# A change to a kernel

A Trainium2 kernel in Tile for eight cores. Each change is traced through the code before it is run; then its result is given, and at the end why.

## The reference

~~~python
import numpy as np
import jax
import jax.numpy as jnp
def _softmax(x, axis=-1):
    return jax.nn.softmax(x, axis=axis)
def _gelu(x):
    return jax.nn.gelu(x, approximate=True)
def _silu(x):
    return jax.nn.silu(x)
def _sigmoid(x):
    return jax.nn.sigmoid(x)
def _layernorm(x, axis=-1, eps=1e-05):
    m = jnp.mean(x, axis=axis, keepdims=True)
    v = jnp.var(x, axis=axis, keepdims=True)
    return (x - m) / jnp.sqrt(v + eps)
def _scatter_add(tgt, idx, src, axis=0):
    return tgt.at[idx].add(src)
def _segment_sum(src, seg, n):
    return jax.ops.segment_sum(src, seg, n)
kernel_name = 'mk_prb_d1_jaxref_r4_c99b77'
def setup_float32(seed: int=0):
    np.random.seed(seed)
    _w = jnp.asarray
    def _L0_attn_setup():
        import jax, jax.numpy as jnp
        import numpy as np
        HIDDEN = 256
        HEADS = 16
        HEAD_DIM = HIDDEN // HEADS
        SCALE = HEAD_DIM ** (-0.5)
        key = jax.random.key(0)
        ks = jax.random.split(key, 9)
        init = 1.0 / np.sqrt(HIDDEN)
        hidden_states = jax.random.normal(ks[0], (8, 256, HIDDEN), dtype=jnp.float32)
        def lin(k):
            kw, kb = jax.random.split(k)
            W = jax.random.uniform(kw, (HIDDEN, HIDDEN), jnp.float32, -init, init)
            b = jax.random.uniform(kb, (HIDDEN,), jnp.float32, -init, init)
            return (W, b)
        Wq, bq = lin(ks[1])
        Wk, bk = lin(ks[2])
        Wv, bv = lin(ks[3])
        Wo, bo = lin(ks[4])
        return {'hidden_states': hidden_states, 'Wq': Wq, 'bq': bq, 'Wk': Wk, 'bk': bk, 'Wv': Wv, 'bv': bv, 'Wo': Wo, 'bo': bo}
    _L0_attn_in = _L0_attn_setup()
    def _L0_ffn_setup():
        import jax, jax.numpy as jnp
        import numpy as np
        N_EXPERTS = 16
        TOPK = 2
        CAPACITY_FACTOR = 1.0
        EPS_GATE = 1e-06
        LN_EPS = 1e-05
        key = jax.random.key(0)
        ks = jax.random.split(key, 8)
        B, S, D, F, E = (4, 512, 256, 1024, N_EXPERTS)
        Fp = F // E
        s = 0.02
        return {'x': jax.random.normal(ks[0], (B, S, D), dtype=jnp.float32), 'wg': s * jax.random.normal(ks[1], (D, E), dtype=jnp.float32), 'bg': jnp.zeros((E,), dtype=jnp.float32), 'w1': s * jax.random.normal(ks[2], (E, D, Fp), dtype=jnp.float32), 'b1': jnp.zeros((E, Fp), dtype=jnp.float32), 'w2': s * jax.random.normal(ks[3], (E, Fp, D), dtype=jnp.float32), 'b2': jnp.zeros((E, D), dtype=jnp.float32), 'gamma': jnp.ones((D,), dtype=jnp.float32), 'beta': jnp.zeros((D,), dtype=jnp.float32)}
    _L0_ffn_in = _L0_ffn_setup()
    _d = {'L0_attn_hidden_states': _L0_attn_in['hidden_states'], 'L0_attn_Wq': _L0_attn_in['Wq'], 'L0_attn_bq': _L0_attn_in['bq'], 'L0_attn_Wk': _L0_attn_in['Wk'], 'L0_attn_bk': _L0_attn_in['bk'], 'L0_attn_Wv': _L0_attn_in['Wv'], 'L0_attn_bv': _L0_attn_in['bv'], 'L0_attn_Wo': _L0_attn_in['Wo'], 'L0_attn_bo': _L0_attn_in['bo'], 'L0_ffn_wg': _L0_ffn_in['wg'], 'L0_ffn_bg': _L0_ffn_in['bg'], 'L0_ffn_w1': _L0_ffn_in['w1'], 'L0_ffn_b1': _L0_ffn_in['b1'], 'L0_ffn_w2': _L0_ffn_in['w2'], 'L0_ffn_b2': _L0_ffn_in['b2'], 'L0_ffn_gamma': _L0_ffn_in['gamma'], 'L0_ffn_beta': _L0_ffn_in['beta']}
    _x0 = _d['L0_attn_hidden_states']
    _d['L0_attn_hidden_states'] = jax.random.normal(jax.random.fold_in(jax.random.key(0), 1), (4, 2048, 256), dtype=_x0.dtype)
    del _x0
    return _d
def reference_float32(L0_attn_hidden_states, L0_attn_Wq, L0_attn_bq, L0_attn_Wk, L0_attn_bk, L0_attn_Wv, L0_attn_bv, L0_attn_Wo, L0_attn_bo, L0_ffn_wg, L0_ffn_bg, L0_ffn_w1, L0_ffn_b1, L0_ffn_w2, L0_ffn_b2, L0_ffn_gamma, L0_ffn_beta):
    def _L0_attn_ref(hidden_states, Wq, bq, Wk, bk, Wv, bv, Wo, bo):
        import jax, jax.numpy as jnp
        import numpy as np
        HIDDEN = 256
        HEADS = 16
        HEAD_DIM = HIDDEN // HEADS
        SCALE = HEAD_DIM ** (-0.5)
        b, s, d = hidden_states.shape
        q = (hidden_states @ Wq.T + bq).reshape(b, s, HEADS, HEAD_DIM)
        k = (hidden_states @ Wk.T + bk).reshape(b, s, HEADS, HEAD_DIM)
        v = (hidden_states @ Wv.T + bv).reshape(b, s, HEADS, HEAD_DIM)
        q = q * SCALE
        scores = jnp.einsum('bqhd,bkhd->bhqk', q, k)
        probs = jax.nn.softmax(scores.astype(jnp.float32), axis=-1).astype(scores.dtype)
        out = jnp.einsum('bhqk,bkhd->bqhd', probs, v).reshape(b, s, d)
        return out @ Wo.T + bo
    def _L0_ffn_ref(x, wg, bg, w1, b1, w2, b2, gamma, beta):
        import jax, jax.numpy as jnp
        import numpy as np
        N_EXPERTS = 16
        TOPK = 2
        CAPACITY_FACTOR = 1.0
        EPS_GATE = 1e-06
        LN_EPS = 1e-05
        B, S, D = x.shape
        E = wg.shape[1]
        capacity = int(CAPACITY_FACTOR * B)
        scores = jax.nn.softmax(x @ wg + bg, axis=-1)
        _, top_i = jax.lax.top_k(scores, TOPK)
        mask = jax.nn.one_hot(top_i, E, dtype=scores.dtype).sum(-2)
        masked = scores * mask
        denom = masked.sum(0, keepdims=True) + EPS_GATE
        route = masked / denom * capacity
        route_e = jnp.transpose(route, (2, 0, 1))
        max_len = S // 2
        _, seq_ids = jax.lax.top_k(route_e, max_len)
        seq_ids = jnp.sort(seq_ids, axis=-1)
        b_idx = jnp.arange(B)[None, :, None]
        xg = x[b_idx, seq_ids]
        h = jnp.einsum('ebld,edf->eblf', xg, w1) + b1[:, None, None, :]
        h = jax.nn.gelu(h, approximate=False)
        out = jnp.einsum('eblf,efd->ebld', h, w2) + b2[:, None, None, :]
        outs = jnp.zeros_like(x).at[b_idx, seq_ids].add(out)
        z = x + outs
        mu = z.mean(-1, keepdims=True)
        var = ((z - mu) ** 2).mean(-1, keepdims=True)
        return (z - mu) / jnp.sqrt(var + LN_EPS) * gamma + beta
    x = L0_attn_hidden_states
    xn = _layernorm(x, axis=-1)
    x = x + _L0_attn_ref(xn, L0_attn_Wq, L0_attn_bq, L0_attn_Wk, L0_attn_bk, L0_attn_Wv, L0_attn_bv, L0_attn_Wo, L0_attn_bo) + _L0_ffn_ref(xn, L0_ffn_wg, L0_ffn_bg, L0_ffn_w1, L0_ffn_b1, L0_ffn_w2, L0_ffn_b2, L0_ffn_gamma, L0_ffn_beta)
    return x
_drawn_inputs = setup_float32
def setup_float32(seed=0):
    import zlib
    import numpy as np
    out = dict(_drawn_inputs(seed))
    spreads = {'L0_ffn_bg': (0.0, 0.757),
     'L0_ffn_b1': (0.0, 2.0),
     'L0_ffn_b2': (0.0, 0.321),
     'L0_ffn_gamma': (1.0, 0.6),
     'L0_ffn_beta': (0.0, 0.8)}
    factors = {'L0_attn_Wq': 8.0,
     'L0_attn_bq': 8.0,
     'L0_attn_Wk': 8.0,
     'L0_attn_bk': 64.0,
     'L0_attn_Wv': 8.0,
     'L0_attn_bv': 5.15,
     'L0_attn_Wo': 4.423,
     'L0_attn_bo': 17.111,
     'L0_ffn_wg': 4.862,
     'L0_ffn_w1': 7.169,
     'L0_ffn_w2': 3.164}
    for name, (base, spread) in spreads.items():
        noise = np.random.default_rng([zlib.crc32(name.encode()), seed]).standard_normal(out[name].shape)
        drawn = base * np.exp(spread * noise) if base else spread * noise
        out[name] = jnp.asarray(drawn.astype(out[name].dtype))
    for name, factor in factors.items():
        out[name] = (out[name] * factor).astype(out[name].dtype)
    return out
def setup_inputs():
    return {k: jnp.asarray(v).astype(jnp.bfloat16) for k, v in setup_float32(0).items()}
def reference(**inputs):
    out = reference_float32(**{k: v.astype(jnp.float32) for k, v in inputs.items()})
    return jax.tree.map(lambda v: v.astype(jnp.bfloat16), out)
~~~

## The kernel

This version passes the check below.

~~~python
import numpy as np
import ml_dtypes
import concourse.bass as bass
from concourse import mybir
BF = mybir.dt.bfloat16
F32 = mybir.dt.float32
F32R = mybir.dt.float32r
I32 = mybir.dt.int32
A = mybir.ActivationFunctionType
OP = mybir.AluOpType
AX = mybir.AxisListType
ET = mybir.EngineType
ALPHA = 3.6
L_LO, L_HI = 1e-30, 1e30
QBS = [(0, 512, range(4)), (512, 256, range(4)), (768, 256, (0, 1)), (768, 128, (2, 3)), (896, 128, (2, 3))]
WIDTH = 1536
def input_shard_spec():
    return {"L0_attn_hidden_states": (("core_a", "core_b"), None, None)}
def _table():
    r = np.arange(128)
    ident = np.eye(128)
    blk = (r[:, None] // 32 == r[None, :] // 32)
    cmask = (r[None, :] == 32 * (r[:, None] // 32) + 16)
    g16 = (r[:, None] % 16 == r[None, :] % 16)
    tri = r[:, None] < r[None, :]
    col16 = (r % 32 == 16)[:, None]
    return np.concatenate([ident, blk, cmask, col16, g16, tri], axis=1).astype(ml_dtypes.bfloat16)
def kernel(tc, ins, outs):
    from contextlib import ExitStack
    with ExitStack() as st:
        st.enter_context(tc.manual_schedule(engines={ET.PE, ET.Activation, ET.DVE, ET.Pool}))
        _body(tc, ins, outs, st)
def _body(tc, ins, outs, st):
    from contextlib import ExitStack
    nc = tc.nc
    names = ["hidden_states", "Wq", "bq", "Wk", "bk", "Wv", "bv", "Wo", "bo"]
    x, Wq, bq, Wk, bk, Wv, bv, Wo, bo = [ins["L0_attn_" + n] for n in names]
    wg, bg, w1, b1, w2, b2, gamma, beta = [
        ins["L0_ffn_" + n] for n in ["wg", "bg", "w1", "b1", "w2", "b2", "gamma", "beta"]]
    out = outs[0]
    GROUPS = [list(range(8))]
    V, S, G, P, Y = nc.vector, nc.scalar, nc.gpsimd, nc.tensor, nc.sync
    tab = nc.inline_tensor(_table(), name="const_tab")
    halves = nc.inline_tensor(np.repeat(np.arange(8) % 2, 128).reshape(8, 128, 1).astype(np.float32), name="half_tab")
    cp = st.enter_context(tc.tile_pool(name="const", bufs=1))
    pm = st.enter_context(tc.psum_pool(name="pm", bufs=1, reuse_waits="tile"))
    qtmp = st.enter_context(tc.tile_pool(name="qtmp", bufs=2, reuse_waits="tile"))
    ph = st.enter_context(tc.tile_pool(name="phase", bufs=1, reuse_waits="tile"))
    pre = ExitStack()
    wp = pre.enter_context(tc.tile_pool(name="wp", bufs=1))
    cols = [0]
    def mm(o, l, r, start, stop, **k):
        cols[0] += r.free_size() * r.partition_size() // 128
        P.matmul(o, lhsT=l, rhs=r, start=start, stop=stop, **k)
    def tr(o, i, idn):
        cols[0] += 128
        P.transpose(o, i, idn)
    pid = nc.sync.partition_id()
    half = nc.sync.snap(pid % 2)
    other = nc.sync.snap(1 - half)
    x_sb = cp.tile([128, 2, 8, 256], BF, name="x_sb")
    xs = x_sb[:].rearrange("p o t d -> p (o t) d")
    xv = x.rearrange("b (h p t) d -> (b h) p t d", h=2, p=128)
    def xload(o, t0):
        hv = half if o == 0 else other
        Y.dma_start(out=x_sb[:, o, t0:t0 + 4], in_=xv[bass.ds(hv, 1)][:, :, t0:t0 + 4, :].rearrange("o p t d -> p (o t) d"))
    consts = cp.tile([128, 641], BF, name="consts")
    wn = {nm: (cp if nm == "o" else wp).tile([128, 2, 256], BF, name="wn_" + nm) for nm in "kqvo"}
    def wload(nm, w, eng):
        eng.dma_start(out=wn[nm][:], in_=w.rearrange("(c p) d -> p c d", p=128))
    w1_bf = wp.tile([128, 2, 16, 64], BF, name="w1_bf")
    S.dma_start(out=consts[:, 0:385], in_=tab[:, 0:385])
    xload(0, 0)
    wload("k", Wk, S)
    wload("q", Wq, S)
    xload(0, 4)
    rows = wp.tile([1, 512], BF, name="rows")
    Y.dma_start(out=rows[:, 0:256], in_=bq.rearrange("(o n) -> o n", o=1))
    wload("v", Wv, Y)
    b1_row = wp.tile([1, 1024], BF, name="b1_row")
    for c in range(2):
        Y.dma_start(out=w1_bf[:, c], in_=w1[:, c * 128:(c + 1) * 128, :].rearrange("e p f -> p e f"))
    xload(1, 0)
    xload(1, 4)
    Y.dma_start(out=b1_row[:], in_=b1.rearrange("(o e) f -> o (e f)", o=1))
    wload("o", Wo, Y)
    Y.dma_start(out=consts[:, 385:641], in_=tab[:, 385:641])
    h_sb = cp.tile([128, 1], F32, name="h_sb")
    Y.dma_start(out=h_sb[:], in_=halves[bass.ds(pid, 1)].rearrange("o p k -> p (o k)"))
    wg_sb = cp.tile([128, 2, 16], BF, name="wg_sb")
    Y.dma_start(out=wg_sb[:], in_=wg.rearrange("(c p) e -> p c e", p=128))
    bv_row = cp.tile([1, 256], BF, name="bv_row")
    Y.dma_start(out=bv_row[:], in_=bv.rearrange("(o n) -> o n", o=1))
    def bcast(ap1d, n, name):
        t = cp.tile([128, n], BF, name=name)
        Y.dma_start(out=t[:], in_=ap1d[:].partition_broadcast(128))
        return t
    bg_b = bcast(bg, 16, "bg_b")
    w2_sb = cp.tile([128, 8, 256], BF, name="w2_sb")
    Y.dma_start(out=w2_sb[:], in_=w2.rearrange("(c two) f d -> (two f) c d", two=2))
    b2_sb = cp.tile([16, 256], BF, name="b2_sb")
    Y.dma_start(out=b2_sb[:], in_=b2[:, :])
    bo_b = bcast(bo, 256, "bo_b")
    ga_b = bcast(gamma, 256, "ga_b")
    be_b = bcast(beta, 256, "be_b")
    ident, blk, cmask = consts[:, 0:128], consts[:, 128:256], consts[:, 256:384]
    g16, tri = consts[:, 385:513], consts[:, 513:641]
    WkT = cp.tile([128, 2, 4, 4, 32], F32R, name="WkT", tag="WkT")
    WqT = cp.tile([128, 2, 4, 4, 32], F32R, name="WqT", tag="WqT")
    WvT = cp.tile([128, 2, 256], F32R, name="WvT")
    WoT = cp.tile([128, 2, 256], BF, name="WoT")
    xn = cp.tile([128, 8, 256], F32R, name="xn")
    xnT = cp.tile([128, 2, 2048], F32R, name="xnT", tag="big")
    v_aug = cp.tile([128, 16, 16, 32], BF, name="v_aug")
    k_aug = [cp.tile([128, 2048], F32R, name=f"k_aug{g}") for g in range(4)]
    q_aug = [cp.tile([128, 1024], F32R, name=f"q_aug{g}") for g in range(4)]
    hT = cp.tile([128, 8, 1024], BF, name="hT")
    kap = cp.tile([128, 4], F32, name="kap")
    bd = cp.tile([128, 4, 128], BF, name="bd")
    cb = cp.tile([128, 4], F32, name="cb")
    bq_pad = cp.tile([128, 4], F32, name="bq_pad")
    b1_sb = cp.tile([128, 8], F32, name="b1_sb")
    col16 = cp.tile([128, 1], F32, name="col16")
    identr = cp.tile([128, 128], F32R, name="identr")
    identf = cp.tile([128, 128], F32, name="identf")
    st6 = cp.tile([128, 16, 6], F32, name="st6")
    mv = cp.tile([128, 16, 2], F32, name="mv")
    rstd = cp.tile([128, 16], F32, name="rstd")
    nmr = cp.tile([128, 16], F32, name="nmr")
    eps = cp.tile([128, 1], F32, name="eps")
    mhalf = cp.tile([128, 4], F32, name="mhalf")
    okall = cp.tile([128, 8, 16], F32, name="okall")
    V.memset(okall[:], 1.0)
    okl = cp.tile([128, 5], F32, name="okl")
    lcp = cp.tile([128, 8, 16], F32, name="lcp")
    w1_sb = wp.tile([128, 2, 1024], F32R, name="w1_sb")
    sq = wp.tile([128, 2, 2, 512], BF, name="sq")
    onec = wp.tile([128, 1], BF, name="onec")
    def misc(dt=F32, n=512):
        return pm.tile([128, n], dt, name="mi", tag="mi")
    def bank2():
        return pm.tile([128, 512], F32, name="av", tag="av")
    def kproj_mm(g, tch, ps):
        for c in range(2):
            mm(ps, WkT[:, c, g].rearrange("p h i -> p (h i)"), xnT[:, c, tch * 512:(tch + 1) * 512], c == 0, c == 1)
    def kproj_ev(g, tch, ps):
        V.tensor_scalar(k_aug[g][:, tch * 512:(tch + 1) * 512], ps, col16[:, 0:1], None, OP.add)
    def qproj_a(g, qh, ps):
        for c in range(2):
            mm(ps, WqT[:, c, g].rearrange("p h i -> p (h i)"), xnT[:, c, qh * 512:(qh + 1) * 512], c == 0, c == 1)
        qs = qproj_ev(g, ps)
        return qs, square(qs)
    def qproj_ev(g, ps):
        qs = qtmp.tile([128, 512], F32, name="qs")
        V.tensor_scalar(qs[:], ps, bq_pad[:, g:g + 1], 0.25, OP.add, OP.mult)
        return qs
    def square(qs):
        q2 = qtmp.tile([128, 512], BF, name="q2")
        V.tensor_tensor(q2[:], qs[:], qs[:], OP.mult)
        return q2
    def qproj_b(g, qh, qs, q2, cps):
        mm(cps, bd[:, g, :], q2[:], True, True)
        V.scalar_tensor_tensor(q_aug[g][:, qh * 512:(qh + 1) * 512], cps, cb[:, g:g + 1], qs[:], OP.add, OP.add)
    with tc.psum_pool(name="pp", bufs=3, reuse_waits="tile") as pp:
        def duo(dt=F32):
            return pp.tile([128, 1024 if dt != BF else 2048], dt, name="duo", tag="duo")
        V.memset(eps[:], 1e-5)
        warm = wp.tile([128, 1], F32, name="warm")
        S.activation(warm[:], eps[:], A.Sqrt)
        zero = wp.tile([128, 512], BF, name="zero")
        V.memset(zero[:], 0.0)
        V.memset(WkT[:].bitcast(F32), 0.0)
        V.memset(WqT[:].bitcast(F32), 0.0)
        V.memset(onec[:], 1.0)
        V.memset(mhalf[:], -0.5)
        phalf = wp.tile([128, 4], F32, name="phalf")
        V.memset(phalf[:], 0.5)
        bqp = wp.tile([1, 4, 4, 32], BF, name="bqp")
        V.memset(bqp[:], 0.0)
        G.memset(v_aug[:, 0:2, :, 16:32], 1.0)
        G.memset(sq[:], 0.0)
        V.tensor_copy(identr[:], ident)
        V.tensor_copy(col16[:], consts[:, 384:385])
        def warmup(n, ps=None):
            ps = ps or misc()
            for _ in range(n):
                mm(ps[:, 0:512], zero[:, 0:128], zero[:], True, True)
        def aggr(t):
            V.bn_aggr(mv[:, t, :], st6[:, t, :])
        def stats(t0, n):
            for t in range(t0, t0 + n):
                V.bn_stats(st6[:, t, :], xs[:, t, :])
                if t > t0:
                    aggr(t - 1)
            aggr(t0 + n - 1)
        def root_own(t0):
            S.activation(rstd[:, t0:t0 + 4], mv[:, t0:t0 + 4, 1], A.Sqrt, bias=eps[:, 0:1])
        def rn_other(t0):
            r4 = rstd[:, t0:t0 + 4]
            G.tensor_scalar(r4, mv[:, t0:t0 + 4, 1], 1e-5, None, OP.add)
            G.tensor_tensor(r4, r4, mhalf[:], OP.pow)
        def norm(eng, dst, t):
            if eng is S:
                S.activation(dst, xs[:, t, :], A.Identity, bias=nmr[:, t:t + 1], scale=rstd[:, t:t + 1])
            else:
                eng.tensor_scalar(dst, xs[:, t, :], mv[:, t, 0:1], rstd[:, t:t + 1], OP.subtract, OP.mult)
        def transp(t0, order):
            tps = [misc()[:].bitcast(F32R), bank2()[:].bitcast(F32R)]
            for j in order:
                for c in range(2):
                    tr(tps[c][:, j * 128:(j + 1) * 128], xn[:, t0 + j, c * 128:(c + 1) * 128], identr[:])
            return [(xnT[:, c, t0 * 128:t0 * 128 + 512], tps[c]) for c in range(2)]
        def wtrans(nm):
            ps = duo(BF)
            for dc in range(2):
                for fc in range(2):
                    tr(ps[:, dc * 256 + fc * 128:dc * 256 + (fc + 1) * 128], wn[nm][:, fc, dc * 128:(dc + 1) * 128], ident)
            src = ps[:, 0:512].rearrange("p (c f) -> p c f", c=2)
            if nm == "v":
                return WvT[:], src
            dst = (WkT if nm == "k" else WqT)[:].rearrange("p c g h i -> p c (g h) i")[:, :, :, 0:16]
            S.copy(dst, src.rearrange("p c (h i) -> p c h i", i=16))
        def expert_mm(ps, c8, qh):
            for c in range(2):
                mm(ps[:, qh * 512:(qh + 1) * 512], w1_sb[:, c, c8 * 128:(c8 + 1) * 128],
                   xnT[:, c, qh * 512:(qh + 1) * 512], c == 0, c == 1)
        def gelu(ps, c8):
            S.activation(hT[:, c8, :], ps[:], A.Gelu, bias=b1_sb[:, c8:c8 + 1])
        def expert_in(c8):
            ps = duo()
            for qh in range(2):
                expert_mm(ps, c8, qh)
            gelu(ps, c8)
        warmup(4)
        wtrans("k")
        wtrans("q")
        warmup(3)
        wv_copy = wtrans("v")
        for i, w in enumerate((WkT, WqT)):
            wv_ = w[:].rearrange("p c g h i -> p c (g h) i")[:, :, :, 0:16]
            G.tensor_tensor(sq[:, i].rearrange("p c (h i) -> p c h i", i=32)[:, :, :, 0:16], wv_, wv_, OP.mult)
        stats(0, 4)
        root_own(0)
        V.bn_stats(st6[:, 4, :], xs[:, 4, :])
        V.tensor_copy(bqp[:, :, :, 0:16], rows[:, 0:256].rearrange("o (g h i) -> o g h i", g=4, h=4))
        V.reciprocal(rstd[:, 0:4], rstd[:, 0:4])
        aggr(4)
        V.scalar_tensor_tensor(nmr[:, 0:4], mv[:, 0:4, 0], -1.0, rstd[:, 0:4], OP.mult, OP.mult)
        for c in range(2):
            G.tensor_copy(w1_sb[:, c], w1_bf[:, c].rearrange("p e f -> p (e f)"))
        norm(S, xn[:, 0], 0)
        norm(V, xn[:, 2], 2)
        norm(V, xn[:, 3], 3)
        norm(S, xn[:, 1], 1)
        S.copy(*wv_copy)
        warmup(3)
        kps = duo()
        for i in range(2):
            for g in range(4):
                for c in range(2):
                    mm(kps[:, i * 4 + g:i * 4 + g + 1], sq[:, i, c, g * 128:(g + 1) * 128], onec[:], c == 0, c == 1)
        for g in range(4):
            mm(kps[:, 16 + g:17 + g], bqp[:, g].rearrange("o h i -> o (h i)"), onec[0:1, :], True, True)
        warmup(3)
        halves_ = transp(0, (0, 2, 3, 1))
        stats(5, 3)
        S.copy(*halves_[0])
        root_own(4)
        V.tensor_copy(*halves_[1])
        S.activation(warm[:], eps[:], A.Gelu)
        t1 = wp.tile([128, 4], F32, name="t1")
        t2 = wp.tile([128, 4], BF, name="t2")
        V.tensor_copy(kap[:], kps[:, 0:4])
        V.tensor_copy(bq_pad[:], kps[:, 16:20])
        V.reciprocal(rstd[:, 4:8], rstd[:, 4:8])
        V.tensor_tensor(t1[:], bq_pad[:], bq_pad[:], OP.mult)
        norm(V, xn[:, 4], 4)
        norm(G, xn[:, 7], 7)
        V.tensor_tensor(t1[:], t1[:], kps[:, 4:8], OP.add)
        for t in range(5, 7):
            norm(V, xn[:, t], t)
        V.scalar_tensor_tensor(nmr[:, 4:8], mv[:, 4:8, 0], -1.0, rstd[:, 4:8], OP.mult, OP.mult)
        V.scalar_tensor_tensor(t2[:], t1[:], 0.0625, kap[:], OP.mult, OP.mult)
        vm, qk = duo(), duo()
        mps = vm[:, 512:1024]
        warmup(2, vm)
        qps = qk[:, 0:512]
        for c in range(2):
            mm(qps, WqT[:, c, 0].rearrange("p h i -> p (h i)"), xnT[:, c, 0:512], c == 0, c == 1)
        kproj_mm(0, 0, qk[:, 512:1024])
        halves_ = transp(4, (0, 1, 3, 2))
        mm(mps[:, 0:4], blk, t2[:], True, True)
        for c8 in range(8):
            mm(mps[:, 8 + c8:9 + c8], b1_row[:, c8 * 128:(c8 + 1) * 128], onec[0:1, :], True, True)
        e0 = duo()
        expert_mm(e0, 0, 0)
        S.copy(*halves_[0])
        V.tensor_copy(*halves_[1])
        expert_mm(e0, 0, 1)
        V.tensor_copy(b1_sb[:], mps[:, 8:16])
        mu = wp.tile([128, 4], F32, name="mu")
        V.tensor_scalar(mu[:], mps[:, 0:4], 1e-12, None, OP.max)
        G.tensor_tensor(mu[:], mu[:], phalf[:], OP.pow)
        gelu(e0, 0)
        expert_in(1)
        qs = qproj_ev(0, qps)
        kproj_ev(0, 0, qk[:, 512:1024])
        q2 = square(qs)
        expert_in(2)
        rmu = wp.tile([128, 4], F32, name="rmu")
        V.reciprocal(rmu[:], mu[:])
        V.tensor_scalar(cb[:], mu[:], col16[:, 0:1], -0.5 * ALPHA, OP.mult, OP.mult)
        V.scalar_tensor_tensor(rmu[:], rmu[:], -0.5 * ALPHA, kap[:], OP.mult, OP.mult)
        for g in range(4):
            V.tensor_scalar(bd[:, g, :], cmask, rmu[:, g:g + 1], None, OP.mult)
        xo = ph.tile([128, 8, 256], F32R, name="xo", tag="base")
        stats(8, 4)
        rn_other(8)
        for c8 in range(3, 8):
            expert_in(c8)
        ps = misc()
        qproj_b(0, 0, qs, q2, ps[:])
        vps = bank2()
        for j in range(2):
            for c in range(2):
                mm(vps[:, j * 256:(j + 1) * 256], xnT[:, c, j * 128:(j + 1) * 128], WvT[:, c, :], c == 0, c == 1)
        stats(12, 4)
        rn_other(12)
        V.tensor_copy(v_aug[:, 0:2, :, 0:16], vps[:].rearrange("p (t h i) -> p t h i", t=2, i=16))
        for t in range(2, 16, 2):
            G.memset(v_aug[:, t:t + 2, :, 16:32], 1.0)
        for t in range(8, 12):
            norm(V, xo[:, t - 8], t)
        for t in range(12, 16):
            norm(G, xo[:, t - 8], t)
        G.tensor_copy(identf[:], ident)
        G.tensor_tensor(nmr[:, 8:16], mv[:, 8:16, 0], rstd[:, 8:16], OP.mult)
        G.tensor_scalar(nmr[:, 8:16], nmr[:, 8:16], -1.0, None, OP.mult)
    pre.close()
    pS = st.enter_context(tc.psum_pool(name="pS", bufs=2, reuse_waits="tile"))
    prb = st.enter_context(tc.tile_pool(name="prb", bufs=4, reuse_waits="tile"))
    osb = st.enter_context(tc.tile_pool(name="osb", bufs=2, reuse_waits="tile"))
    lp = st.enter_context(tc.tile_pool(name="late", bufs=1, reuse_waits="tile"))
    base = ph.tile([128, 8, 256], F32, name="base", tag="base")
    send = lp.tile([128, 8 * 256 + 16], BF, name="send")
    onq = lp.tile([128, 8, 256], BF, name="onq")
    G.memset(onq[:], 0.0)
    maskT = ph.tile([16, 1024], BF, name="maskT")
    def pack(qbs):
        banks = []
        for bi, (q0, w, gs) in enumerate(qbs):
            r = 512 // w
            for g in gs:
                for k0 in range(0, 16, r):
                    for h in range(4):
                        banks.append([(bi, g, k0 + j, h, j * w, w, q0) for j in range(r)])
        chunks = []
        for i in range(0, len(banks), WIDTH // 512):
            part_ = banks[i:i + WIDTH // 512]
            ch = [(u[:4] + (512 * n + u[4],) + u[5:], u[4]) for n, b_ in enumerate(part_) for u in b_]
            ch.sort(key=lambda e: (e[0][0], e[0][1], e[1]))
            chunks.append(([e[0] for e in ch], 512 * len(part_)))
        return chunks
    def normalise(q0, w, g, o):
        nt, t0 = w // 128, q0 // 128
        ps = misc(F32R)
        for t in range(nt):
            tr(ps[:, t * 128:(t + 1) * 128], o[:, t * 128:(t + 1) * 128], identr[:])
        pv = ps[:, 0:w].rearrange("p (t h i) -> p t h i", t=nt, h=4).bitcast(F32)
        lv = lcp[:, t0:t0 + nt, 4 * g:4 * g + 4]
        rl = osb.tile([128, 4, 4], F32, name="rl")
        last = q0 + w == 1024 and g == 3
        if last:
            V.reciprocal(rl[:, 0:nt], pv[:, :, :, 16])
        else:
            V.tensor_scalar(lv, pv[:, :, :, 16], 1e-35, None, OP.max)
            V.reciprocal(rl[:, 0:nt], lv)
        dst = onq[:, t0:t0 + nt, g * 64:(g + 1) * 64].rearrange("p t (h i) -> p t h i", h=4)
        V.tensor_tensor(dst, pv[:, :, :, 0:16], rl[:, 0:nt].unsqueeze(3).to_broadcast([128, nt, 4, 16]), OP.mult)
        if last:
            V.tensor_copy(lv, pv[:, :, :, 16])
        else:
            within(okall[:, t0:t0 + nt, 4 * g:4 * g + 4], lv)
    def within(ok, lv):
        V.tensor_scalar(ok, lv, L_HI, None, OP.is_le)
        V.scalar_tensor_tensor(ok, lv, L_LO, ok, OP.is_ge, OP.mult)
    def attention(qbs, lanes, done):
        chunks = pack(qbs)
        av, left = {}, {}
        hist = []
        urgent, held, heavy = [], [], [False]
        quads = {}
        def collect(ch, p):
            for (bi, g, kt, h, c, w, q0) in ch[0]:
                quads.setdefault((bi, g, kt), []).append((h, p, c, w))
        def avs(i, drain=False):
            for key in sorted(k for k in quads if len(quads[k]) == 4):
                bi, g, kt = key
                if (bi, g) not in av:
                    av[bi, g] = pm.tile([128, 512], F32, name="av", tag="av")
                    left[bi, g] = 16
                first, last = left[bi, g] == 16, left[bi, g] == 1
                for h, p, c, w in sorted(quads.pop(key), key=lambda e: e[0]):
                    mm(av[bi, g][32 * h:32 * h + 32, 0:w], v_aug[:, kt, 4 * g + h, :], p[:, c:c + w],
                       first, last, tile_position=(0, 32 * h))
                left[bi, g] -= 1
                if last:
                    o = osb.tile([128, 512], F32R, name="o")
                    V.tensor_copy(o[:, 0:w], av[bi, g][:, 0:w])
                    urgent.append((i, bi, g, o))
                    if not drain:
                        return
        def step(i):
            if held:
                if next(held[0]) != "hold":
                    held.pop()
                return
            if urgent and urgent[0][0] < i:
                _, bi, g, o = urgent.pop(0)
                q0, w, _ = qbs[bi]
                normalise(q0, w, g, o)
                done(bi, g)
                return
            if i < 20 or not (lanes[1] or lanes[0]):
                order = (0, 1)
            elif state["heavy"]:
                order = () if heavy[0] and i < len(chunks) else (1, 0)
            else:
                order = (1, 0) if heavy[0] else (0, 1)
            for ln in order:
                while lanes[ln]:
                    try:
                        if next(lanes[ln][0]) == "hold":
                            held.append(lanes[ln][0])
                        return
                    except StopIteration:
                        lanes[ln].pop(0)
        spare = 0
        for i, ch in enumerate(chunks):
            s = pS.tile([128, WIDTH], F32, name="s")
            for n in (min(spare, 512), spare - 512):
                if n > 0:
                    mm(s[:, 0:n], w2_sb[:, 0, 0:128], w2_sb[:, 0:2].rearrange("p c d -> p (c d)")[:, 0:n], True, True)
            for (bi, g, kt, h, c, w, q0) in ch[0]:
                mm(s[:, c:c + w], k_aug[g][32 * h:32 * h + 32, kt * 128:(kt + 1) * 128],
                   q_aug[g][32 * h:32 * h + 32, q0:q0 + w], True, True, tile_position=(32 * h, 0))
            p = prb.tile([128, WIDTH], BF, name="p")
            S.activation(p[:, :ch[1]], s[:, :ch[1]], A.Exp)
            hist.append((ch, p))
            if len(hist) > 2:
                collect(*hist.pop(0))
            avs(i)
            if i == 0:
                ps = misc()
                for _ in range(5):
                    mm(ps[:], w2_sb[:, 0, 0:128], w2_sb[:, 0:2].rearrange("p c d -> p (c d)"), True, True)
                continue
            c0 = cols[0]
            step(i)
            heavy[0] = cols[0] - c0 >= 800
            spare = max(0, (768 if i < 140 else 704) - cols[0] + c0)
        while hist:
            collect(*hist.pop(0))
        avs(len(chunks), True)
        while urgent or any(lanes):
            step(len(chunks) + 1)
    def fill_v(t0):
        ps = misc()
        for j in range(2):
            for c in range(2):
                mm(ps[:, j * 256:(j + 1) * 256], xnT[:, c, (t0 + j) * 128:(t0 + j + 1) * 128], WvT[:, c, :], c == 0, c == 1)
        V.tensor_copy(v_aug[:, t0:t0 + 2, :, 0:16], ps[:].rearrange("p (t h i) -> p t h i", t=2, i=16))
    def fill_k(tch):
        ps = misc()
        kproj_mm(0, tch, ps[:])
        kproj_ev(0, tch, ps[:])
    def fill_x(t0, c):
        ps = misc(F32R)
        for j in range(4):
            tr(ps[:, j * 128:(j + 1) * 128], xo[:, t0 - 8 + j, c * 128:(c + 1) * 128], identr[:])
        V.tensor_copy(xnT[:, c, t0 * 128:t0 * 128 + 512], ps[:])
    def rest():
        for f, *a in [(fill_v, 2), (fill_k, 1), (fill_v, 4), (fill_x, 8, 0), (fill_x, 8, 1), (fill_v, 6), (fill_k, 2),
                      (fill_v, 8), (fill_v, 10), (fill_x, 12, 0), (fill_x, 12, 1), (fill_k, 3), (fill_v, 12), (fill_v, 14)]:
            f(*a)
            yield
    def prep_k(g):
        for tch in range(4):
            ps = misc()
            kproj_mm(g, tch, ps[:])
            kproj_ev(g, tch, ps[:])
            yield
    def prep_q(g, qh):
        ps = misc()
        qs, q2 = qproj_a(g, qh, ps[:])
        yield
        ps = misc()
        qproj_b(g, qh, qs, q2, ps[:])
        yield
    state = {"heavy": True}
    def gate():
        xT = ph.tile([128, 2, 2048], BF, name="xT", tag="base")
        for hf in range(2):
            for c in range(2):
                ps = misc(BF, 1024)
                for j in range(8):
                    tr(ps[:, j * 128:(j + 1) * 128], xs[:, hf * 8 + j, c * 128:(c + 1) * 128], ident)
                V.tensor_copy(xT[:, c, hf * 1024:(hf + 1) * 1024], ps[:])
                yield
        state["heavy"] = False
        lg = lp.tile([128, 16, 16], F32, name="lg")
        ps = misc()
        for t in range(16):
            for c in range(2):
                mm(ps[:, t * 16:(t + 1) * 16], xT[:, c, t * 128:(t + 1) * 128], wg_sb[:, c, :], c == 0, c == 1)
        ones = lp.tile([128, 128], BF, name="ones")
        V.memset(ones[:], 1.0)
        cs = lp.tile([128, 16], F32, name="cs")
        b3 = lambda a: a.unsqueeze(2).to_broadcast([128, 16, 16])
        e3 = lambda a: a.unsqueeze(1).to_broadcast([128, 16, 16])
        V.tensor_tensor(lg[:], ps[:, 0:256].rearrange("p (t e) -> p t e", e=16), b3(rstd[:]), OP.mult)
        yield
        ps = misc()
        for c in range(2):
            mm(ps[:, 0:16], ones[:], wg_sb[:, c, :], c == 0, c == 1)
        V.tensor_copy(cs[:], ps[:, 0:16])
        ex = lp.tile([128, 16, 16], F32, name="ex")
        V.tensor_tensor(ex[:], b3(nmr[:]), e3(cs[:]), OP.mult)
        yield
        V.tensor_tensor(lg[:], lg[:], ex[:], OP.add)
        V.tensor_tensor(lg[:], lg[:], e3(bg_b[:]), OP.add)
        m1 = lp.tile([128, 16], F32, name="m1")
        V.tensor_reduce(m1[:], lg[:], AX.X, OP.max)
        V.tensor_tensor(lg[:], lg[:], b3(m1[:]), OP.subtract)
        yield
        S.activation(ex[:], lg[:], A.Exp)
        yield
        V.tensor_reduce(m1[:], ex[:], AX.X, OP.add)
        V.reciprocal(m1[:], m1[:])
        V.tensor_tensor(ex[:], ex[:], b3(m1[:]), OP.mult)
        yield
        V.tensor_reduce(m1[:], ex[:], AX.X, OP.max)
        V.tensor_tensor(lg[:], ex[:], b3(m1[:]), OP.is_ge)
        yield
        V.scalar_tensor_tensor(lg[:], lg[:], -4.0, ex[:], OP.mult, OP.add)
        V.tensor_reduce(m1[:], lg[:], AX.X, OP.max)
        yield
        V.tensor_scalar(m1[:], m1[:], 0.0, None, OP.max)
        V.tensor_tensor(lg[:], ex[:], b3(m1[:]), OP.is_ge)
        V.tensor_tensor(ex[:], ex[:], lg[:], OP.mult)
        yield
        allm = cp.tile([128, 8, 128], F32, name="allm")
        mine = lp.tile([128, 128], F32, name="mine")
        V.tensor_copy(mine[:], ex[:, 0:8, :].rearrange("p t e -> p (t e)"))
        with tc.collective(replica_groups=GROUPS, shared_outs=[allm[:]], sems=1) as cc:
            inc = cc.remote_dma_broadcast_einops(allm[:], mine[:], remote_sem=cc.sems[0], repeat="R p f -> S p R f")
            cc.wait_inc(cc.sems[0], inc, acquire=[allm[:]])
        state["ex"], state["allm"] = ex, allm
        yield
    def denominators():
        allm, ex = state["allm"], state["ex"]
        dn = lp.tile([128, 2, 128], F32, name="dn")
        for par in range(2):
            V.tensor_tensor(dn[:, par], allm[:, par], allm[:, par + 2], OP.add)
            V.tensor_tensor(dn[:, par], dn[:, par], allm[:, par + 4], OP.add)
            V.tensor_tensor(dn[:, par], dn[:, par], allm[:, par + 6], OP.add)
            yield
        V.tensor_scalar(dn[:], dn[:], 1e-6, None, OP.add)
        V.reciprocal(dn[:, 0], dn[:, 0])
        yield
        V.reciprocal(dn[:, 1], dn[:, 1])
        h1 = lp.tile([128, 1], F32, name="h1")
        V.tensor_scalar(h1[:], h_sb[:], -1.0, 1.0, OP.mult, OP.add)
        yield
        rd = lp.tile([128, 2, 128], F32, name="rd")
        V.tensor_scalar(rd[:, 0], dn[:, 0], h1[:, 0:1], None, OP.mult)
        V.scalar_tensor_tensor(rd[:, 0], dn[:, 1], h_sb[:, 0:1], rd[:, 0], OP.mult, OP.add)
        V.tensor_scalar(rd[:, 1], dn[:, 1], h1[:, 0:1], None, OP.mult)
        V.scalar_tensor_tensor(rd[:, 1], dn[:, 0], h_sb[:, 0:1], rd[:, 1], OP.mult, OP.add)
        exf = ex[:].rearrange("p (o t) e -> p o (t e)", o=2)
        V.scalar_tensor_tensor(rd[:], exf, 4.0, rd[:], OP.mult, OP.mult)
        state["rd"] = rd
        yield
    def select():
        rd = state["rd"]
        RT = lp.tile([128, 256], F32, name="RT")
        ps = misc()
        for o in range(2):
            tr(ps[:, o * 128:(o + 1) * 128], rd[:, o], identf[:])
        V.tensor_copy(RT[:], ps[:, 0:256])
        cand = lp.tile([128, 1], I32, name="cand")
        V.memset(cand[:], 1 << 30)
        cnt = lp.tile([128, 1], BF, name="cnt")
        kb = lp.tile([128, 1], I32, name="kb")
        junk = lp.tile([128, 256], BF, name="junk")
        for bit in range(30, -1, -1):
            V.tensor_scalar(junk[:], RT[:], cand[:].bitcast(F32)[:, 0:1], None, OP.is_ge, OP.add, accum_out=cnt[:])
            yield
            ps = misc()
            mm(ps[:, 0:1], g16, cnt[:], True, True)
            V.tensor_scalar(kb[:], ps[:, 0:1], 1023.5, float(1 << bit), OP.is_lt, OP.mult)
            V.scalar_tensor_tensor(cand[:], cand[:], (1 << bit) >> 1, kb[:], OP.bitwise_or, OP.bitwise_xor)
        T = cand
        Tf = T[:].bitcast(F32)[:, 0:1]
        gtT = lp.tile([128, 256], BF, name="gtT")
        eqT = lp.tile([128, 256], BF, name="eqT")
        cg = lp.tile([128, 1], F32, name="cg")
        ce = lp.tile([128, 1], F32, name="ce")
        V.tensor_scalar(gtT[:], RT[:], Tf, None, OP.is_gt, OP.add, accum_out=cg[:])
        V.tensor_scalar(eqT[:], RT[:], Tf, None, OP.is_equal)
        V.tensor_reduce(ce[:], eqT[:, 128:256], AX.X, OP.add)
        V.tensor_tensor(ce[:], ce[:], h_sb[:], OP.mult)
        yield
        bc = lp.tile([128, 2, 128], BF, name="bc")
        V.tensor_copy(bc[:, 0], cg[:].to_broadcast([128, 128]))
        V.tensor_copy(bc[:, 1], ce[:].to_broadcast([128, 128]))
        ge = lp.tile([128, 2, 8, 16], BF, name="ge")
        ps = misc(BF, 1024)
        tr(ps[:, 0:128], gtT[:, 0:128], ident)
        tr(ps[:, 128:256], eqT[:, 0:128], ident)
        V.tensor_copy(ge[:].rearrange("p a t e -> p (a t e)"), ps[:, 0:256])
        yield
        ps = misc()
        mm(ps[:, 0:16], bc[:, 0], g16[:, 0:16], True, False)
        mm(ps[:, 0:16], bc[:, 1], g16[:, 0:16], False, False)
        for t in range(8):
            mm(ps[:, 0:16], tri, ge[:, 1, t], False, t == 7)
        lim = lp.tile([128, 16], F32, name="lim")
        V.tensor_scalar(lim[:], ps[:, 0:16], -1.0, 1024.0, OP.mult, OP.add)
        cum = lp.tile([128, 8, 16], F32, name="cum")
        V.memset(cum[:, 0], 0.0)
        for t in range(7):
            V.tensor_tensor(cum[:, t + 1], cum[:, t], ge[:, 1, t], OP.add)
            if t == 3:
                yield
        yield
        V.tensor_tensor(cum[:], cum[:], lim[:].unsqueeze(1).to_broadcast([128, 8, 16]), OP.is_lt)
        V.tensor_tensor(cum[:], cum[:], ge[:, 1], OP.mult)
        mk = lp.tile([128, 8, 16], BF, name="mk")
        V.tensor_tensor(mk[:], cum[:], ge[:, 0], OP.add)
        yield
        ps = misc(BF, 1024)
        for t in range(8):
            tr(ps[0:16, t * 128:(t + 1) * 128], mk[:, t, :], ident)
        V.tensor_copy(maskT[:], ps[0:16, :])
        md = nc.dram_tensor("mask_rows", [16, 1024], BF)
        Y.dma_start(out=md[:, :], in_=maskT[:])
        mb = cp.tile([128, 8, 1024], BF, name="mb", tag="big")
        for two in range(2):
            src = md[:, :].rearrange("(c two) t -> two c t", two=2)[two]
            Y.dma_start(out=mb[two * 64:(two + 1) * 64], in_=src.partition_broadcast(64))
        state["mb"] = mb
        for _ in range(5):
            yield
    one1 = lp.tile([1, 1], BF, name="one1")
    G.memset(one1[:], 1.0)
    bo2 = lp.tile([128, 256], F32, name="bo2")
    def ffn():
        ps = misc(BF, 1024)
        for dc in range(2):
            for fc in range(2):
                tr(ps[:, dc * 256 + fc * 128:dc * 256 + (fc + 1) * 128], wn["o"][:, fc, dc * 128:(dc + 1) * 128], ident)
        V.tensor_copy(WoT[:], ps[:, 0:512].rearrange("p (c f) -> p c f", c=2))
        yield
        bvr = lp.tile([128, 2, 128], BF, name="bvr")
        ps = misc()
        for c in range(2):
            mm(ps[:, c:c + 1], bv_row[:, c * 128:(c + 1) * 128], one1[:], True, True)
        for c in range(2):
            V.tensor_copy(bvr[:, c], ps[:, c:c + 1].to_broadcast([128, 128]))
        yield
        ps = misc()
        for c in range(2):
            mm(ps[:, 0:256], bvr[:, c], WoT[:, c, :], c == 0, c == 1)
        V.tensor_tensor(bo2[:], ps[:, 0:256], bo_b[:], OP.add)
        V.tensor_tensor(bo2[:], bo2[:], be_b[:], OP.add)
        xr = [cp.tile([128, 4, 256], F32, name=f"xr{w}", tag=w) for w in ("WkT", "WqT")]
        for t in range(8):
            G.tensor_tensor(xr[t // 4][:, t % 4], xs[:, t, :], bo2[:], OP.add)
        yield
        mb = state["mb"]
        mv2 = lp.tile([128, 8, 2], F32, name="mv2")
        def mask(t):
            h = hT[:, :, t * 128:(t + 1) * 128]
            V.tensor_tensor(h, h, mb[:, :, t * 128:(t + 1) * 128], OP.mult)
        mask(0)
        yield
        for t in range(8):
            ps = misc()
            for c8 in range(8):
                if c8 == 4:
                    if t < 7:
                        mask(t + 1)
                    yield "hold"
                mm(ps[:, 0:256], hT[:, c8, t * 128:(t + 1) * 128], w2_sb[:, c8, :], c8 == 0, False)
            mm(ps[:, 0:256], maskT[:, t * 128:(t + 1) * 128], b2_sb[:], False, True)
            V.tensor_tensor(base[:, t], ps[:, 0:256], xn[:, t, :], OP.add)
            s6 = osb.tile([128, 6], F32, name="s6")
            V.bn_stats(s6[:], base[:, t])
            V.bn_aggr(mv2[:, t], s6[:])
            yield
        ve = lp.tile([128, 8], F32, name="ve")
        V.tensor_scalar(ve[:], mv2[:, :, 1], 1e-5, None, OP.add)
        yi = lp.tile([128, 8], I32, name="yi")
        V.tensor_scalar(yi[:], ve[:].bitcast(I32), 1, None, OP.logical_shift_right)
        V.tensor_scalar(yi[:], yi[:], -1.0, float(0x5f3759df), OP.mult, OP.add)
        y = yi[:].bitcast(F32)
        tt = lp.tile([128, 8], F32, name="tt")
        yield
        for n in range(4):
            V.tensor_tensor(tt[:], y, y, OP.mult)
            V.tensor_tensor(tt[:], tt[:], ve[:], OP.mult)
            V.tensor_scalar(tt[:], tt[:], -0.5, 1.5, OP.mult, OP.add)
            V.tensor_tensor(y, y, tt[:], OP.mult)
            if n % 2:
                yield
        state["ln"] = mv2, y, xr
        yield
    def finish_base(t):
        mv2, y, xr = state["ln"]
        V.scalar_tensor_tensor(base[:, t], base[:, t], mv2[:, t, 0:1], ga_b[:], OP.subtract, OP.mult)
        V.scalar_tensor_tensor(base[:, t], base[:, t], y[:, t:t + 1], xr[t // 4][:, t % 4], OP.mult, OP.add)
    def project(t, src_add, dst, chunks, first=True):
        ps = misc(BF, 1024)
        onT = osb.tile([128, 256], BF, name="onT")
        lo, n = chunks[0][0], len(chunks)
        for c, _, _ in chunks:
            tr(ps[:, c * 128:(c + 1) * 128], onq[:, t, c * 128:(c + 1) * 128], ident)
        V.tensor_copy(onT[:, lo * 128:(lo + n) * 128], ps[:, lo * 128:(lo + n) * 128])
        if first:
            finish_base(t)
        yield
        ps = misc()
        for i, (c, r0, r1) in enumerate(chunks):
            mm(ps[:, 0:256], onT[r0:r1, c * 128:(c + 1) * 128], WoT[r0:r1, c, :], i == 0, i == n - 1)
        V.tensor_tensor(dst, ps[:, 0:256], src_add, OP.add)
        yield
    ov = out.rearrange("b (h p t) d -> p (b h) t d", h=2, p=128)
    ALL = [(0, 0, 128), (1, 0, 128)]
    FIRST3 = [(0, 0, 128), (1, 0, 64)]
    def exchange(t0, nt, every):
        n = nt * 256
        with tc.collective(replica_groups=GROUPS, shared_outs=[every], sems=1) as cc:
            inc = cc.remote_dma_broadcast_einops(every, send[:, t0 * 256:t0 * 256 + n], remote_sem=cc.sems[0], repeat="R p f -> S p R f")
            cc.wait_inc(cc.sems[0], inc, acquire=[every])
        if nt == 1:
            Y.dma_start(out=ov[:, :, t0, :], in_=every)
            return
        for r in range(8):
            Y.dma_start(out=ov[:, r, t0:t0 + nt, :], in_=every[:, r].rearrange("p (t d) -> p t d", d=256))
    def block_out(bi):
        q0, w, _ = QBS[bi]
        t0, nt = q0 // 128, w // 128
        for t in range(t0, t0 + nt):
            yield from project(t, base[:, t], send[:, t * 256:(t + 1) * 256], ALL)
        if bi == 0:
            every = cp.tile([128, 8, nt * 256], BF, name="every0", tag="big")[:]
        elif bi == 3:
            every = state["ev"][0]
        else:
            ev2 = cp.tile([128, 2, 8 * 512], BF, name="ev2", tag="big")
            state["ev"] = [ev2[:, 1, o:o + 2048].rearrange("p (r d) -> p r d", r=8) for o in (0, 2048)]
            every = ev2[:, 0].rearrange("p (r f) -> p r f", r=8)
        exchange(t0, nt, every)
        yield
    okone = lp.tile([128, 1], BF, name="okone")
    G.memset(okone[:], 1.0)
    not16 = lp.tile([128, 1], F32, name="not16")
    G.tensor_scalar(not16[:], col16[:], -1.0, 1.0, OP.mult, OP.add)
    part = lp.tile([128, 256], F32, name="part")
    def partial_out():
        V.tensor_reduce(okl[:, 4:5], okall[:].rearrange("p t h -> p (t h)"), AX.X, OP.min)
        yield from project(7, base[:, 7], part[:], FIRST3)
    okm = lp.tile([128, 1], F32, name="okm")
    def blend(a, b, at):
        for n, _ in enumerate(b):
            yield
            if n in at:
                next(a)
                yield
    def queries(qh, gs):
        a, b = [prep_q(g, qh) for g in gs]
        for it in (a, b, a, b):
            next(it)
            yield
    lead = [rest()] + [blend(prep_q(g, 0), prep_k(g), (0, 2)) for g in (1, 2, 3)] + [queries(1, (0, 1)), queries(1, (2, 3))]
    lanes = [lead, [gate(), denominators(), select(), ffn()]]
    def done(bi, g):
        if g == 3 and bi in (0, 1, 3):
            lanes[1].append(block_out(bi))
        if g == 2 and bi == 4:
            lanes[0].append(partial_out())
    attention(QBS, lanes, done)
    ps = pS.tile([128, WIDTH * 2], BF, name="s", tag="s")
    onT = osb.tile([128, 256], BF, name="onT")
    tr(ps[:, 0:128], onq[:, 7, 128:256], ident)
    within(okl[:, 0:4], lcp[:, 7, 12:16])
    V.tensor_copy(onT[:, 0:128], ps[:, 0:128])
    V.tensor_reduce(okm[:], okl[:], AX.X, OP.min)
    ps = pS.tile([128, WIDTH], F32, name="s", tag="s")
    mm(ps[:, 0:256], onT[64:128, 0:128], WoT[64:128, 1, :], True, True)
    V.tensor_tensor(send[:, 7 * 256:8 * 256], ps[:, 0:256], part[:], OP.add)
    oks = lp.tile([128, 8], F32, name="oks")
    every = state["ev"][1]
    HALF = [slice(0, 64), slice(64, 128)]
    with tc.collective(replica_groups=GROUPS, shared_outs=[every, oks[:]], sems=3) as cc:
        ok_inc = cc.remote_dma_broadcast_einops(oks[:].unsqueeze(2), okm[:], remote_sem=cc.sems[2], repeat="R p f -> S p R f")
        incs = [cc.remote_dma_broadcast_einops(every[hp], send[hp, 7 * 256:8 * 256], remote_sem=cc.sems[n], repeat="R p f -> S p R f")
                for n, hp in enumerate(HALF)]
        cc.wait_inc(cc.sems[2], ok_inc, acquire=[oks[:]])
        for n, hp in enumerate(HALF):
            cc.wait_inc(cc.sems[n], incs[n], acquire=[every[hp]])
    for hp in HALF:
        Y.dma_start(out=ov[hp, :, 7, :], in_=every[hp])
    okp = lp.tile([128, 1], BF, name="okp")
    V.tensor_reduce(okm[:], oks[:], AX.X, OP.min)
    V.tensor_copy(okp[:], okm[:])
    ps = misc()
    mm(ps[0:1, 0:1], okp[:], okone[:], True, True)
    bad = lp.tile([1, 1], I32, name="bad")
    V.tensor_scalar(bad[:], ps[0:1, 0:1], 127.5, None, OP.is_lt)
    flag = nc.values_load(bad[0:1, 0:1], min_val=0, max_val=1)
    with tc.If(flag > 0):
        for g in range(4):
            V.tensor_scalar(q_aug[g][:], q_aug[g][:], not16[:, 0:1], None, OP.mult)
        for g in range(4):
            for t in range(8):
                mx = osb.tile([128, 2, 4], F32, name="mx")
                for h in range(4):
                    for kh in range(2):
                        sp = pS.tile([128, WIDTH], F32, name="s", tag="s")
                        for k in range(2):
                            mm(sp[:, k * 512:(k + 1) * 512], q_aug[g][32 * h:32 * h + 32, t * 128:(t + 1) * 128],
                               k_aug[g][32 * h:32 * h + 32, kh * 1024 + k * 512:kh * 1024 + (k + 1) * 512], True, True,
                               tile_position=(32 * h, 0))
                        V.tensor_reduce(mx[:, kh, h:h + 1], sp[:, 0:1024], AX.X, OP.max)
                mneg = osb.tile([128, 4, 32], F32, name="mneg")
                V.memset(mneg[:], 0.0)
                V.tensor_tensor(mx[:, 0], mx[:, 0], mx[:, 1], OP.max)
                V.tensor_scalar(mneg[:, :, 16], mx[:, 0], -1.0, None, OP.mult)
                ps = misc()
                tr(ps[:, 0:128], mneg[:].rearrange("p h i -> p (h i)"), identf[:])
                qt = q_aug[g][:, t * 128:(t + 1) * 128]
                V.tensor_tensor(qt, qt, ps[:, 0:128], OP.add)
        attention(QBS, [[], []], lambda bi, g: None)
        for t in range(8):
            for _ in project(t, base[:, t], send[:, t * 256:(t + 1) * 256], ALL, False):
                pass
        for t in range(0, 8, 4):
            exchange(t, 4, cp.tile([128, 8, 1024], BF, name=f"again{t}", tag="big")[:])
~~~

## The check

Each version is built for the chip and then run in the instruction-level simulator with its race detector on. The run must end, and the outputs must be finite and agree with the reference within bounds. A version can fail by a data race, a semaphore race, a deadlock, NaN or inf, wrong values, a read of memory that it has not written, or a refusal by the build. The simulator fills memory that was never written with NaN and refuses most reads of bytes that still belong to an earlier tile. Tile gives a tile its slot at its first write; tiles of one tag take their slots in the order in which the code first writes them, while other ready work may be reordered; a deadlock over slots is found when the kernel is built.

## Change 1, to the kernel above

~~~diff
--- before.py
+++ after.py
@@ -10,7 +10,7 @@
 OP = mybir.AluOpType
 AX = mybir.AxisListType
 ET = mybir.EngineType
-ALPHA = 3.6
+ALPHA = 14.0
 L_LO, L_HI = 1e-30, 1e30
 QBS = [(0, 512, range(4)), (512, 256, range(4)), (768, 256, (0, 1)), (768, 128, (2, 3)), (896, 128, (2, 3))]
 WIDTH = 1536
~~~

### Trace

1. The diff has one hunk: `ALPHA` goes from 3.6 to 14.0. It is read in two places, `V.tensor_scalar(cb[:], mu[:], col16[:, 0:1], -0.5 * ALPHA, ...)` and `V.scalar_tensor_tensor(rmu[:], rmu[:], -0.5 * ALPHA, kap[:], ...)`. Through `cb` and `bd` it reaches row 16 of each 32-row head in `q_aug`. No tile, tag, bank, semaphore, shape or index changes.

2. What the row does. `kproj_ev` adds `col16` to `k_aug`, so row 16 of each head is 1 there. `qproj_b` puts `cb + bd^T q2` into row 16 of `q_aug`. Every score of a query is therefore shifted by -0.5*ALPHA*(mu + v/mu), where v is the sum of kap*q^2, the estimated score variance. By the mean inequality the shift is at least ALPHA*sqrt(v) below zero.

3. Size of mu. Wq and Wk are uniform within 8/16 = 0.5, so each entry has variance 0.083 and a column sum of squares over 256 is about 21.3. `t2` is 0.0625*(21.3 + bq^2)*21.3, about 28 to 30. `blk` sums 16 of them, about 455 to 480, and the root gives mu near 21 to 22.

4. Size of the scores. Over 2048 keys the largest score is about 3.5 to 4 times sqrt(v). With 3.6 the shift is near 76 at v = mu^2 and the maximum near 72, so the denominator stays inside 1e-30..1e30. With 14 the exponent at the best key is 4*sqrt(v) - 7*mu - 7*v/mu. With r = sqrt(v)/mu that is -mu*(7 + 7r^2 - 4r), whose mildest value, at r = 2/7, is -6.43*mu, about -135.

5. Does anything survive Exp? fp32 and the bf16 tile `p` both reach down to roughly e^-103 with subnormals. e^-135 is below that, and a typical query is near e^-220. So `p` is zero for practically every query, and `av` holds zeros, column 16 (the sum over the ones in `v_aug`) included.

6. Does the ordinary normalisation survive a zero sum? `V.tensor_scalar(lv, pv[:, :, :, 16], 1e-35, None, OP.max)` precedes the reciprocal, so `rl` is 1e35, finite in fp32, and 0*1e35 = 0. `within` then sets `okall` to 0, because 1e-35 is below `L_LO`. These blocks, (0,0) through (4,2), stay finite.

7. The last block. `last = q0 + w == 1024 and g == 3` is true for bi 4 (896 + 128) with g = 3. There the code runs `V.reciprocal(rl[:, 0:nt], pv[:, :, :, 16])` straight on PSUM, with no max. 1/0 is inf in `rl`. The next line multiplies `pv[:, :, :, 0:16]`, which is 0, by inf, and NaN goes into `onq[:, 7, 192:256]`.

8. Where does that go? The tail transposes `onq[:, 7, 128:256]`, copies to `onT`, multiplies `onT[64:128]` by `WoT`, and adds `part` into `send[:, 7*256:8*256]`. The collective broadcasts that, and the DMAs write it to `ov[hp, :, 7, :]`. NaN reaches PSUM, SBUF and the output tensor.

9. Does the fallback repair it? `within(okl[:, 0:4], lcp[:, 7, 12:16])` sees zeros, which fail `is_ge` 1e-30, so `okm` is 0 on every core. `oks` carries it to all eight, the matmul gives 0 < 127.5, and `flag` is 1. Inside the If, `not16` zeroes row 16, the true maximum is subtracted, and attention runs again with sums of at least about 1. `onq`, `send` and the output are wholly rewritten with finite values.

10. Is the rewritten result right? `project(..., False)` leaves `base` alone, as `finish_base` ran already, and `exchange` covers tiles 0..3 and 4..7. All cores take the same branch because every core holds all eight `oks` columns. No race or wrong value shows there.

11. Weighing. The shift pushes every denominator to zero, and a path meant to stay finite has one unguarded reciprocal, giving inf and then NaN before the fallback runs. The final output would be finite, so a pass remains possible if only final values are judged. The inf and NaN themselves are certain on every schedule and come first, so non-finite values on the way are the forecast.

Verdict before the run: it produces NaN or inf (chance of passing: 27 in 100).

### Result

The version produced NaN or inf.

~~~text
concourse.bass_interp.WorkerFailure: Worker process crashed during simulation: 1 (exit code 1), 2 (exit code 1), 3 (exit code 1), 4 (exit code 1), 5 (exit code 1), 6 (exit code 1), 7 (exit code 1), 8 (exit code 1)
Worker 1 raised bass_rust.NonfiniteError: rl_4000 has 8192 nonfinite elements, 100%
(The other workers' errors are in this exception's `raised`, and on stderr.)
~~~

## Trying a fix

Step 7 found it. `rl_4000` is the last block's `rl`, and 8192 matches its broadcast read, 128*1*4*16, at `nt` = 1; 100% means every sum was zero. The repair must clamp that sum as the other blocks do, keeping it below `L_LO` for the final check.

~~~diff
--- before.py
+++ after.py
@@ -371,14 +371,9 @@
         rl = osb.tile([128, 4, 4], F32, name="rl")
         last = q0 + w == 1024 and g == 3
-        if last:
-            V.reciprocal(rl[:, 0:nt], pv[:, :, :, 16])
-        else:
-            V.tensor_scalar(lv, pv[:, :, :, 16], 1e-35, None, OP.max)
-            V.reciprocal(rl[:, 0:nt], lv)
+        V.tensor_scalar(lv, pv[:, :, :, 16], 1e-35, None, OP.max)
+        V.reciprocal(rl[:, 0:nt], lv)
         dst = onq[:, t0:t0 + nt, g * 64:(g + 1) * 64].rearrange("p t (h i) -> p t h i", h=4)
         V.tensor_tensor(dst, pv[:, :, :, 0:16], rl[:, 0:nt].unsqueeze(3).to_broadcast([128, nt, 4, 16]), OP.mult)
-        if last:
-            V.tensor_copy(lv, pv[:, :, :, 16])
-        else:
+        if not last:
             within(okall[:, t0:t0 + nt, 4 * g:4 * g + 4], lv)
     def within(ok, lv):
~~~

The clamp makes the last `rl` at most 1e35, and zero numerators stay zero. `lcp` keeps 1e-35, so `within` still fails it and all cores enter `tc.If`. No tile or bank is added. The new risk is the fallback itself, which now has to run to its end: its row-wise maximum, second attention and two exchanges inside the arm. By the code they rewrite the whole output with sums near or above 1, so a pass is likely. Chance of passing: 80 in 100.

The patched version passed the check.

The run confirms that with `ALPHA = 14.0` kept, flooring the last sum cures the fault. The patched version was not run on a chip. The run does not show the branch taken; by the code it is the fallback, so the first pass's result is discarded. The underflow of the sums remains, and by the code the final output comes from the fallback with or without the floor. The patch removes the inf that the checker refuses and does not make the first pass usable. Nothing was measured of the sums: "100% means every sum was zero" says too much, as a sum below about 2.9e-39 also gives inf.

## Why change 1 failed

The last `rl` holds 128*4 = 512 values, so the 8192 of the message are those of the broadcast read. The run therefore stopped at the instruction that reads the nonfinite value, before any later code could write over what that value makes. Before the change, `ALPHA = 3.6` protected the unfloored reciprocal by keeping the row sums well away from zero.

By the code, the fallback rewrites `onq`, `send` and the output. On a chip, by the same reading, the NaN that this inf makes would be overwritten, and only the checker objects.

The trace in hindsight. The forecast was right. Step 7 decided it, and step 6 closed the other blocks.

Step 4's "the maximum near 72" disagrees with its own "3.5 to 4 times sqrt(v)": with mu near 21.3 that is 75 to 85, against a shift of about 77.

Step 5's "the bf16 tile `p` both reach down to roughly e^-103" is false for bf16, whose smallest subnormal is 2^-133, about e^-92. Neither changes the result.

The run settles step 11's doubt: an intermediate inf is enough to fail once an instruction such as this `V.tensor_tensor` reads it. The NaN of steps 7 and 8 was not reached. The patched version, which likely enters the fallback, passed, and that supports steps 9 and 10 on the final values.

To carry over. When a constant that shifts the exponent of a softmax changes, work out whether the row sums can underflow to zero, and check every reciprocal of such a sum for a floor. A fallback that later rewrites the output does not excuse an inf that a VectorE arithmetic instruction reads as float on the way under this check.
